# A change to a kernel

A Trainium2 kernel in raw Bass. Each change is traced through the code before it is run; then its result is given, and at the end why.

## The inputs

From the reference program:

~~~python
kernel_name = 'mk_adaln_d1_jaxref_r4_bb4f68'
~~~

The reference program's inputs, by name, type and shape:

~~~text
L0_attn_x: float32 [8, 2048, 256]
L0_attn_Wq: float32 [256, 1024]
L0_attn_Wk: float32 [256, 1024]
L0_attn_Wv: float32 [256, 1024]
L0_attn_Wo: float32 [1024, 256]
L0_attn_Wa: float32 [256, 16]
L0_attn_ba: float32 [16]
L0_ffn_gate_W: float32 [256, 8]
L0_ffn_gate_b: float32 [8]
L0_ffn_expert_W: float32 [8, 256, 256]
L0_ffn_expert_b: float32 [8, 256]
L0_c: float32 [8, 256]
L0_wmod: float32 [256, 1536]
~~~

## The kernel

This version passes the check below. Parts that the changes do not touch are left out, as marked.

~~~python
import concourse.bass as bass
from concourse import mybir
from contextlib import ExitStack
F32 = mybir.dt.float32
F32R = mybir.dt.float32r
ALU = mybir.AluOpType
ACT = mybir.ActivationFunctionType
AX_X = mybir.AxisListType.X
BATCH, SEQ, D = 8, 2048, 256
HEADS, DH = 16, 64
P_DIM = HEADS * DH
EXPERTS = 8
LN_EPS = 1e-5
DEN_EPS = 1e-6
# ... lines 15 to 19 left out
CH = 128
HALF = CH // 2
SLICE = CH // 4
NCH = 4
GT = CH * NCH
NG = BATCH * SEQ // GT
GPB = SEQ // GT
KT = D // 128
PAIRS = HEADS // 2
PT = P_DIM // 128
VW = DH + 1
LO = 32
ROWS = LO + HEADS
ROWS_A = 64
def after(eng, sem, count):
    if isinstance(count, int) and count <= 0:
        return
    eng.wait_ge(sem, count)
def exists(T):
    return not isinstance(T, int) or 0 <= T < NG
def leads(T):
    return isinstance(T, int) and T == -1
# ... lines 42 to 50 stand in the diff
def batch_row(T):
    b = T // GPB if isinstance(T, int) else T >> (GPB.bit_length() - 1)
    return b if isinstance(b, int) else b.with_bounds(min_val=0, max_val=BATCH - 1)
def attention_steps(eng, step):
    for T in (-1, 0, 1):
# ... lines 56 to 61 left out
    for T in (NG - 2, NG - 1):
# ... lines 63 to 68 left out
    for T in range(GPB):
# ... lines 70 to 73 left out
    for T in range(NG - GPB, NG):
        group(T, T % GPB)
def adaln_block(nc, x, Wq, Wk, Wv, Wo, Wa, ba, gate_W, gate_b, expert_W, expert_b, c, wmod, out):
    tokens = x.rearrange("b (g c p) d -> (b g) p c d", p=CH, c=NCH)
    out_tokens = out.rearrange("b (g c p) d -> (b g) p c d", p=CH, c=NCH)
    x1_dram = nc.dram_tensor("x1_dram", [NG, CH, NCH, D], F32, kind="Internal").ap()
    gates_dram = nc.dram_tensor("gates_dram", [2, BATCH, D], F32, kind="Internal").ap()
# ... lines 81 to 87 stand in the diff
    with ExitStack() as ctx:
        def sb(name, shape, dt=F32):
            return ctx.enter_context(nc.sbuf_tensor(name, shape, dt))
        def sem(name):
            return ctx.enter_context(nc.semaphore(name))
        w_names = ["wq", "wk", "wv"]
        w_hi = {n: sb(n + "_hi", [128, KT, P_DIM], F32R) for n in w_names}
        w_lo = {n: sb(n + "_lo", [128, KT, P_DIM], F32R) for n in w_names}
        wo_hi, wo_lo = (sb("wo_" + h, [128, PT, D], F32R) for h in ("hi", "lo"))
        wa = sb("wa", [128, KT, HEADS])
# ... lines 98 to 105 stand in the diff
        half_neg = sb("half_neg", [128, NCH])
        silu_t = sb("silu_t", [128, KT, BATCH])
        x_in = sb("x_in", [128, NCH, D])
# ... lines 109 to 115 left out
        h_hi = [sb(f"h_hi{i}", [128, KT, GT], F32R) for i in range(2)]
        h_lo = [sb(f"h_lo{i}", [128, KT, GT], F32R) for i in range(2)]
        v_sb = sb("v_sb", [128, NCH, HEADS, VW])
# ... lines 119 to 148 stand in the diff
        silu_e = sem("silu_e"); silu_step = sem("silu_step"); silu_ps = sem("silu_ps"); siluT_ready = sem("siluT_ready")
        mod_ps = sem("mod_ps"); mod_ready = sem("mod_ready"); gates_step = sem("gates_step")
        gates_stored = sem("gates_stored"); ga_loaded = sem("ga_loaded"); ba_ready = sem("ba_ready")
        x_loaded = sem("x_loaded"); res_loaded = sem("res_loaded"); x1_stored = sem("x1_stored")
        ln_step = sem("ln_step"); var_ready = sem("var_ready"); rstd_ready = sem("rstd_ready"); xn_ready = sem("xn_ready")
        hT_ps = sem("hT_ps"); h32_ready = sem("h32_ready"); h_hi_ready = sem("h_hi_ready"); h_lo_ready = sem("h_lo_ready")
        z_ps = sem("z_ps"); zb_ready = sem("zb_ready"); z_exp = sem("z_exp"); a_step = sem("a_step"); a_split = sem("a_split"); a_ready = sem("a_ready")
        arow_ps = sem("arow_ps"); az_ready = sem("az_ready")
        lam_step = sem("lam_step"); lam_hi_ready = sem("lam_hi_ready"); lam_ready = sem("lam_ready")
        v_ps = sem("v_ps"); v_ready = sem("v_ready")
        wo_ps = sem("wo_ps"); wo_scaled = sem("wo_scaled"); x1_ready = sem("x1_ready")
        stats_seen = sem("stats_seen")
        q_ps = sem("q_ps"); q_exp = sem("q_exp"); q_neg = sem("q_neg"); q_pos = sem("q_pos"); q_ready = sem("q_ready")
        k_ps = sem("k_ps"); k_exp = sem("k_exp"); k_neg = sem("k_neg"); k_pos = sem("k_pos"); k_ready = sem("k_ready")
        abc_ps = sem("abc_ps"); decay_ready = sem("decay_ready")
        lam_ps = sem("lam_ps"); qs_ready = sem("qs_ready"); lam_end_ready = sem("lam_end_ready")
        s_ps = sem("s_ps"); p_ready = sem("p_ready")
        ktr_ps = sem("ktr_ps"); kd_ready = sem("kd_ready")
        u_ps = sem("u_ps"); state_step = sem("state_step"); entry_clamped = sem("entry_clamped")
        num_ps = sem("num_ps"); den_step = sem("den_step"); o_ready = sem("o_ready")
        oT_ps = sem("oT_ps"); oT_hi_ready = sem("oT_hi_ready"); oT_lo_ready = sem("oT_lo_ready")
# ... lines 170 to 177 stand in the diff
                 (Wk, w_hi["wk"], w_lo["wk"], p_flat[:, 0:W]),
                 (Wo[0:P_DIM // 2], wo_hi[:, 0:PT // 2, :], wo_lo[:, 0:PT // 2, :], wide(x_res[:, :, :], "c d")),
                 (Wo[P_DIM // 2:], wo_hi[:, PT // 2:, :], wo_lo[:, PT // 2:, :], wide(qs_sb[:, :, :], "a n"))]
# ... lines 181 to 186 left out
        def _(sp):
            wm = wmod.rearrange("(k p) n -> p k n", p=128)
            sp.dma_start(c_sb, c).then_inc(small_loaded, 16)
            sp.dma_start(ba2[:, :], ba.partition_broadcast(128)).then_inc(small_loaded, 16)
# ... lines 191 to 197 stand in the diff
                rows = src.rearrange("(k p) n -> p k n", p=128)
                sp.dma_start(raw.rearrange("p (k n) -> p k n", n=src.shape[1]), rows).then_inc(w_loaded[n], 16)
            sp.wait_ge(gates_step, 4)
            sp.dma_start(gates_dram.rearrange("s b d -> b s d"), gates).then_inc(gates_stored, 16)
            sp.wait_ge(gates_stored, 16)
            sp.dma_start(ga[:, :, :], gates_dram[0].partition_broadcast(128)).then_inc(ga_loaded, 16)
            def step(T, s, u):
# ... lines 205 to 208 left out
                if u == 0 and exists(T):
                    if isinstance(T, int) and T == 0:
                        sp.wait_ge(lo_split, WO0 + 1)
# ... lines 212 to 221 left out
        def _(pool):
# ... lines 223 to 252 left out
            def lam_low(T):
                pool.wait_ge(lam_hi_ready, T + 1)
                hi, lo = (lam[at:at + HEADS, :, :].rearrange("r c i -> r (c i)") for at in (0, LO))
                pool.tensor_tensor(lo, lam_row[:, :], hi.bitcast(F32), ALU.subtract).then_inc(lam_ready, 1)
            def add_residual(T, j):
                if j == 0:
                    pool.wait_ge(res_loaded, (T + 1) * 16)
                pool.wait_ge(wo_scaled, T * 2 + j + 1)
                rows = x_res[:, 2 * j:2 * j + 2, :]
                pool.tensor_tensor(rows, rows, xn[:, 2 * j:2 * j + 2, :], ALU.add).then_inc(x1_ready, 1)
# ... lines 263 to 278 stand in the diff
                if leads(T) and u == 4:
                    pool.wait_ge(lo_split, WV + 1)
                    pool.memset(v_sb[:, :, :, DH:VW], 1.0).then_inc(ones_ready, 1)
# ... lines 282 to 288 stand in the diff
        @block.scalar
        def _(act):
            act.wait_ge(small_loaded, 16 * SMALL)
            act.activation(c_e, c_sb, ACT.Exp, scale=-1.0).then_inc(silu_e, 1)
            def split_weight(n):
                _, hi, _, raw = big_w[n]
                act.wait_ge(w_loaded[n], 16)
                act.activation(wide(hi[:, :, :], "k n"), raw, ACT.Copy).then_inc(hi_split, 1)
            def v_out(T, half, ch):
                act.wait_ge(v_ps, T * 8 + half * NCH + ch + 1)
                hs = half * (HEADS // 2)
                act.activation(v_sb[:, ch, hs:hs + HEADS // 2, 0:DH],
                               DENSE[:, :].rearrange("p (h d) -> p h d", d=DH), ACT.Copy).then_inc(v_ready, 1)
            def h_out(T, s, kt):
# ... lines 303 to 306 left out
                act.activation(h32[:, kt, :], DENSE[:, :], ACT.Identity, bias=mod[:, 0, kt, bass.ds(b, 1)],
                               scale=mod[:, 1, kt, bass.ds(b, 1)]).then_inc(h32_ready, 1)
                act.wait_ge(h32_ready, T * 2 + kt + 1)
                act.activation(h_hi[s][:, kt, :], h32[:, kt, :], ACT.Copy).then_inc(h_hi_ready, 1)
            def dense_out(T, s, u, part):
                job, of, so, k = dense_at(T, s, u, part)
                if job == "v":
                    v_out(of, k // NCH, k % NCH)
                if job == "h":
                    h_out(of, so, k)
# ... lines 317 to 354 stand in the diff
                dense_out(T, s, u, 1)
                if leads(T):
                    for n in SPLIT_AT.get(u, ()):
                        split_weight(n)
                if exists(T):
                    n = T * PAIRS + u
                    act.wait_ge(oT_ps, n + 1)
                    act.activation(oT_hi[:, u, :], K[:, :], ACT.Copy).then_inc(oT_hi_ready, 1)
# ... lines 363 to 369 left out
        def _(pe):
            pe.wait_ge(consts_ready, 8)
            pe.wait_ge(silu_step, 3)
            for kt in range(KT):
                mm = pe.transpose(DENSE[:, kt * BATCH:(kt + 1) * BATCH], c_e[:, kt * 128:(kt + 1) * 128],
# ... lines 375 to 392 stand in the diff
            def three_pass(dst, pairs):
                last = len(pairs) - 1
                for n, (s_hi, s_lo, m_hi, m_lo) in enumerate(pairs):
                    pe.matmul(dst, s_hi, m_hi, start=(n == 0), stop=False)
                    pe.matmul(dst, s_hi, m_lo, start=False, stop=False)
                    mm = pe.matmul(dst, s_lo, m_hi, start=False, stop=(n == last))
                return mm
            def project(Tn, sn, p, w, dst, done):
                h, l = h_hi[sn], h_lo[sn]
                cols = slice(p * 128, (p + 1) * 128)
# ... lines 403 to 410 stand in the diff
                for ch in range(NCH):
                    mm = pe.transpose(DENSE[:, ch * CH:(ch + 1) * CH], xn[:, ch, kt * 128:(kt + 1) * 128], ident[:, :])
# ... lines 413 to 418 stand in the diff
                            mm = pe.matmul(DENSE[at:at + SLICE, ch * HEADS:(ch + 1) * HEADS],
                                           h32[:, kt, ch * CH + at:ch * CH + at + SLICE], wa[:, kt, :],
                                           start=(kt == 0), stop=(kt == KT - 1))
# ... lines 422 to 428 stand in the diff
                mm.then_inc(arow_ps, 1)
# ... lines 430 to 445 stand in the diff
                    pe.wait_ge(lo_split, WV + 1)
                pe.wait_ge(h_lo_ready, T * 2 + 2)
                tok = slice(ch * CH, (ch + 1) * CH)
                cols = slice(half * 512, (half + 1) * 512)
                three_pass(DENSE[:, :], [(h_hi[s][:, kt, tok], h_lo[s][:, kt, tok], w_hi["wv"][:, kt, cols],
# ... lines 451 to 457 stand in the diff
                else:
                    pe.wait_ge(wo_scaled, T * 2 + 1)
                for i in range(2):
                    tok = slice((2 * j + i) * CH, (2 * j + i + 1) * CH)
                    mm = three_pass(DENSE[:, i * D:(i + 1) * D],
                                    [(oT_hi[:, pt, tok], oT_lo[:, pt, tok], wo_hi[:, pt, :], wo_lo[:, pt, :])
                                     for pt in range(PT)])
                mm.then_inc(wo_ps, 1)
            def dense_job(T, s, u, part):
                job, of, so, k = dense_at(T, s, u, part)
                if job == "wo":
                    wo_job(of, k)
                if job == "v":
                    v_job(of, so, k // NCH, k % NCH)
                if job == "h":
                    h_job(of, k)
                if job == "z":
                    z_job(of)
                if job == "a":
                    arow_job(of)
            def step(T, s, u):
                n = T * PAIRS + u
# ... lines 480 to 572 stand in the diff
            dve.wait_ge(silu_e, 1)
            dve.tensor_scalar(c_e, c_e, 1.0, None, ALU.add).then_inc(silu_step, 1)
            dve.wait_ge(silu_step, 1)
            dve.reciprocal(c_e, c_e).then_inc(silu_step, 1)
            dve.wait_ge(silu_step, 2)
            dve.tensor_tensor(c_e, c_e, c_sb, ALU.mult).then_inc(silu_step, 1)
            dve.tensor_scalar(ba2[:, :], ba2[:, :], DECAY_BIAS_SHIFT, None, ALU.add).then_inc(ba_ready, 1)
            dve.wait_ge(silu_ps, 1)
# ... lines 581 to 588 stand in the diff
                dve.wait_ge(hi_split, n + 1)
                dve.tensor_tensor(wide(lo[:, :, :], "k n"), raw, wide(hi[:, :, :], "k n").bitcast(F32), ALU.subtract)\
                   .then_inc(lo_split, 1)
            def wo_out(T, s, j):
# ... lines 593 to 598 left out
                dve.tensor_tensor(xn[:, 2 * j:2 * j + 2, :], DENSE[:, :].rearrange("p (c d) -> p c d", d=D), gb,
                                  ALU.mult).then_inc(wo_scaled, 1)
# ... lines 601 to 623 left out
            def sigmoid_step(T, k):
                a, hi, lo = (a_cols[:, :, at:at + HEADS] for at in (ROWS_A, 0, LO))
                if k == 0:
                    dve.wait_ge(z_exp, T + 1)
                    dve.tensor_scalar(a_tok[:, :, :], a_tok[:, :, :], 1.0, None, ALU.add).then_inc(a_step, 1)
                if k == 1:
                    after(dve, arow_ps, T)
                    dve.wait_ge(a_step, T * 3 + 1)
                    dve.reciprocal(a.bitcast(F32), a_tok[:, :, :]).then_inc(a_step, 1)
                if k == 2:
                    dve.wait_ge(a_step, T * 3 + 2)
                    dve.tensor_copy(hi, a.bitcast(F32)).then_inc(a_step, 1)
                if k == 3:
                    dve.wait_ge(a_step, T * 3 + 3)
                    dve.tensor_tensor(lo, a.bitcast(F32), hi.bitcast(F32), ALU.subtract).then_inc(a_split, 1)
                if k == 4:
                    dve.wait_ge(a_split, T + 1)
                    dve.memset(a_cols[0:1, :, 0:ROWS].bitcast(F32), 0.0).then_inc(a_ready, 1)
            def decay_products(T):
                dve.wait_ge(arow_ps, T + 1)
                after(dve, lam_ready, T)
                for ch in range(NCH):
                    tok = slice(ch * CH, (ch + 1) * CH)
                    dve.tensor_tensor_scan(lam_row[:, tok], DENSE[ROWS_A:ROWS_A + HEADS, tok], zero_row[:, :], 1.0,
                                           ALU.mult, ALU.add).then_inc(lam_step, 1)
            def dense_out(T, s, u, part):
                job, of, so, k = dense_at(T, s, u, part)
                if job == "wo":
                    wo_out(of, so, k)
                if job == "z":
# ... lines 654 to 724 stand in the diff
                                    Q[:, :].rearrange("p (c i) -> p c i", i=CH)[:, :, CH - 1:CH]).then_inc(lam_end_ready, 1)
# ... lines 726 to 736 stand in the diff
                if exists(T):
# ... lines 738 to 743 stand in the diff
            mods = SA[:, 0:MOD_A * KT * BATCH].rearrange("p (m k b) -> p m k b", k=KT, b=BATCH)
            for m in range(MOD_A):
                dve.tensor_scalar(mod[:, m, :, :], mods[:, m, :, :], float(m % 2), None, ALU.add)\
                   .then_inc(mod_ready, 1)
            g_ps = SB[0:BATCH, :].rearrange("b (s d) -> b s d", s=2)
            dve.tensor_scalar(gates_sign, g_ps, 0.0, 2.0, ALU.is_ge, ALU.mult).then_inc(gates_step, 1)
            dve.tensor_scalar(gates, g_ps, -1.0, None, ALU.mult).then_inc(gates_step, 1)
# ... lines 751 to 753 left out
            dve.scalar_tensor_tensor(gates, gates_sign, -1.0, gates, ALU.add, ALU.mult).then_inc(gates_step, 1)
            attention_steps(dve, step)
def expert_phase(nc, x1_dram, gates_dram, gate_W, gate_b, expert_W, expert_b, out_tokens, mod, ident, bank):
    EW = EXPERTS * D
    EB = 512 // D
    BLOCKS = 2 * EXPERTS // EB
    EB_ROWS = 2 * LO + EXPERTS
    BLOCK_ADDS = 2 * EB
    with ExitStack() as ctx:
        def sb(name, shape, dt=F32):
            return ctx.enter_context(nc.sbuf_tensor(name, shape, dt))
        def sem(name):
            return ctx.enter_context(nc.semaphore(name))
# ... lines 767 to 786 left out
        comb = [sb(f"comb{i}", [128, NCH, EXPERTS]) for i in range(2)]
        comb_cols = sb("comb_cols", [128, NCH, EB_ROWS], F32R)
# ... lines 789 to 795 stand in the diff
        out_stored = [sem(f"out_stored{i}") for i in range(GPB)]
        ln_step = sem("ln2_step"); var_ready = sem("var2_ready"); rstd_ready = sem("rstd2_ready"); xn_ready = sem("xn2_ready")
        hT_ps = sem("h2T_ps"); h32_ready = sem("h2_32_ready"); h_hi_ready = sem("h2_hi_ready"); h_lo_ready = sem("h2_lo_ready")
# ... lines 799 to 811 left out
        def _(sp):
# ... lines 813 to 841 left out
        def _(pool):
# ... lines 843 to 847 left out
            def result(T, s, pair):
# ... lines 849 to 854 left out
                rows = x1[s][:, 2 * pair:2 * pair + 2, :]
# ... lines 856 to 868 left out
        def _(act):
            def group(T, s):
# ... lines 871 to 882 left out
                for kt in range(KT):
                    act.wait_ge(hT_ps, Tn * 2 + kt + 1)
                    act.activation(h32[:, kt, :], HT[:, :], ACT.Identity, bias=mod[:, 2, kt, bass.ds(b, 1)],
                                   scale=mod[:, 3, kt, bass.ds(b, 1)]).then_inc(h32_ready, 1)
# ... lines 887 to 1124 left out
~~~

## The check

Each version is built for the chip and then run in the instruction-level simulator with its race detector on. The run must end, and the outputs must be finite and agree with the reference within bounds. A version can fail by a data race, a semaphore race, a deadlock, NaN or inf, wrong values, a read of memory that it has not written, or a refusal by the build. The simulator fills memory that was never written with NaN and refuses most reads of bytes that still belong to an earlier tile.

## Change 1, to the kernel above

~~~diff
--- before.py
+++ after.py
@@ -42,9 +42,9 @@
 def unit(T, u, ahead):
     Tn, p = (T, u + ahead) if u + ahead < PAIRS else (T + 1, u + ahead - PAIRS)
     return Tn, p, Tn * PAIRS + p
-DENSE_JOBS = {(0, 0): ("wo", -1, 0), (0, 1): ("wo", -1, 1), (1, 0): ("v", 0, 4), (1, 1): ("v", 0, 5),
-              (2, 0): ("v", 0, 6), (2, 1): ("h", 1, 0), (3, 0): ("v", 0, 7), (3, 1): ("h", 1, 1), (4, 0): ("z", 1, 0),
-              (4, 1): ("v", 1, 0), (5, 0): ("a", 1, 0), (5, 1): ("v", 1, 1), (6, 0): ("v", 1, 2), (7, 0): ("v", 1, 3)}
+DENSE_JOBS = {(0, 0): ("wo", -1, 0), (0, 1): ("wo", -1, 1), (1, 1): ("v", 0, 6), (2, 0): ("v", 0, 7), (2, 1): ("h", 1, 0),
+              (3, 0): ("h", 1, 1), (3, 1): ("v", 1, 0), (4, 0): ("z", 1, 0), (4, 1): ("v", 1, 1), (5, 0): ("a", 1, 0),
+              (5, 1): ("v", 1, 2), (6, 1): ("v", 1, 3), (7, 0): ("v", 1, 4), (7, 1): ("v", 1, 5)}
 def dense_at(T, s, u, part):
     job, ahead, k = DENSE_JOBS.get((u, part), (None, 0, 0))
     return (job, T + ahead, s if ahead == 0 else 1 - s, k) if exists(T + ahead) else (None, T, s, k)
@@ -81,7 +81,9 @@
     with ExitStack() as keep:
         mod = keep.enter_context(nc.sbuf_tensor("mod", [128, 4, KT, BATCH], F32))
         ident = keep.enter_context(nc.sbuf_tensor("ident", [128, 128], F32))
-        bank = [keep.enter_context(nc.psum_tensor(f"bank{i}", [128, 512], F32)) for i in range(8)]
+        bank = [keep.enter_context(nc.psum_tensor(f"bank{i}", [128, 512], F32)) for i in range(5)]
+        pair = keep.enter_context(nc.psum_tensor("bank_pair", [128, 2, 512], F32))
+        bank += [pair, keep.enter_context(nc.psum_tensor("bank7", [128, 512], F32))]
         attention_phase(nc, tokens, Wq, Wk, Wv, Wo, Wa, ba, c, wmod, x1_dram, gates_dram, mod, ident, bank)
         expert_phase(nc, x1_dram, gates_dram, gate_W, gate_b, expert_W, expert_b, out_tokens, mod, ident, bank)
 def attention_phase(nc, tokens, Wq, Wk, Wv, Wo, Wa, ba, c, wmod, x1_dram, gates_dram, mod, ident, bank):
@@ -98,8 +100,8 @@
         ba2 = sb("ba2", [128, HEADS])
         ga = sb("ga", [128, BATCH, D])
         eye4 = sb("eye4", [128, NCH, CH])
-        head_sel = sb("head_sel", [ROWS, HEADS, DH], F32R)
-        head_sel32 = sb("head_sel32", [ROWS, HEADS])
+        head_sel = sb("head_sel", [128, HEADS, DH], F32R)
+        head_sel32 = sb("head_sel32", [128, HEADS])
         zero_row = sb("zero_row", [HEADS, CH])
         bound = sb("bound", [128, NG // 2])
         neg_bound = sb("neg_bound", [128, NG // 2])
@@ -119,30 +121,30 @@
         a_tok = sb("a_tok", [128, NCH, HEADS])
         a_cols = sb("a_cols", [128, NCH, ROWS_A + HEADS], F32R)
         lam_row = sb("lam_row", [HEADS, GT])
-        az = [sb(f"az{i}", [ROWS, NCH, CH], F32R) for i in range(2)]
-        lam = sb("lam", [ROWS, NCH, CH], F32R)
+        az = [sb(f"az{i}", [128, NCH, CH], F32R) for i in range(2)]
+        lam = sb("lam", [128, NCH, CH], F32R)
         oT_hi = sb("oT_hi", [128, PT, GT], F32R)
         oT_lo = sb("oT_lo", [128, PT, GT], F32R)
-        q_sb = sb("q_sb", [128, GT])
-        k_sb = sb("k_sb", [128, GT])
-        positive = sb("positive", [128, GT])
+        qk_sb = sb("qk_sb", [128, 2, GT])
+        q_sb, k_sb = qk_sb[:, 0, :], qk_sb[:, 1, :]
+        q_plus = sb("q_plus", [128, GT])
+        k_plus = sb("k_plus", [128, GT])
         qs_sb = sb("qs_sb", [128, 2, GT])
         lam_end = sb("lam_end", [128, 2, NCH])
         decay = sb("decay", [128, 2, GT])
         p_sb = sb("p_sb", [128, 2, 2, GT])
         kd_sb = sb("kd_sb", [128, NCH, 128])
-        s_mid = sb("s_mid", [128, 2, NCH - 1, 2 * VW])
-        carry = sb("carry", [128, 2, PAIRS, 2 * VW])
+        s_mid = sb("s_mid", [128, 2, NCH - 1, VW])
+        carry = sb("carry", [128, 2, PAIRS, VW])
         den = sb("den", [128, 2, NCH])
         rden = sb("rden", [128, 2, NCH])
         o_sb = sb("o_sb", [128, NCH, 128])
         c_sb, c_e = h32[0:BATCH, 0, 0:D], h32[0:BATCH, 0, D:2 * D]
         gates = kd_sb[0:BATCH, :, :].rearrange("b c n -> b (c n)").rearrange("b (s d) -> b s d", s=2)
         gates_sign = o_sb[0:BATCH, :, :].rearrange("b c n -> b (c n)").rearrange("b (s d) -> b s d", s=2)
-        Q, K, SA, SB, KTR, NUM0, NUM1, DENSE = bank
+        Q, K, SA, SB, KTR, NUM, DENSE = bank
         S = [SA, SB]
-        U = [KTR[:, ch * 2 * VW:(ch + 1) * 2 * VW] for ch in range(NCH - 1)] + [NUM0[:, 0:2 * VW]]
-        NUM = [NUM0, NUM1]
+        U = [KTR[:, ch * VW:(ch + 1) * VW] for ch in range(NCH)]
         wmod_loaded = sem("wmod_loaded"); small_loaded = sem("small_loaded"); w_loaded = [sem(f"w_loaded{i}") for i in range(5)]
         hi_split = sem("hi_split"); lo_split = sem("lo_split")
         consts_ready = sem("consts_ready"); carry_ready = sem("carry_ready"); ones_ready = sem("ones_ready"); fills = sem("fills")
@@ -170,8 +172,8 @@
         def wide(t, dims):
             return t.rearrange(f"p {dims} -> p ({dims})")
         p_flat, v_flat = wide(p_sb[:, :, :, :], "a h n"), wide(v_sb[:, :, :, :], "c h v")
-        carry_flat = wide(carry[:, :, :, :], "a h v")
-        wmod_half = [t[:, 0:KT * 3 * D].rearrange("p (k n) -> p k n", k=KT) for t in (p_flat, carry_flat)]
+        wmod_part = [[t[:, 0:3 * D] for t in (p_flat, p_flat[:, 3 * D:])],
+                     [wide(t[:, :, :], "a n")[:, 0:3 * D] for t in (decay, qk_sb)]]
         W, WO = KT * P_DIM, PT // 2 * D
         WQ, WV, WK, WO0, WO1 = range(5)
         big_w = [(Wq, w_hi["wq"], w_lo["wq"], v_flat[:, 0:W]), (Wv, w_hi["wv"], w_lo["wv"], v_flat[:, W:2 * W]),
@@ -191,7 +193,8 @@
             sp.dma_start(wa[:, :, :], Wa.rearrange("(k p) n -> p k n", p=128)).then_inc(small_loaded, 16)
             sp.dma_start(x_in[:, :, :], tokens[0]).then_inc(x_loaded, 16)
             for half in range(2):
-                sp.dma_start(wmod_half[half], wm[:, :, half * 3 * D:(half + 1) * 3 * D]).then_inc(wmod_loaded, 16)
+                for kt in range(KT):
+                    sp.dma_start(wmod_part[half][kt], wm[:, kt, half * 3 * D:(half + 1) * 3 * D]).then_inc(wmod_loaded, 16)
             for n, (src, _, _, raw) in enumerate(big_w):
                 if n == WK:
                     sp.wait_ge(mod_ps, 1)
@@ -263,16 +266,15 @@
             def step(T, s, u):
                 Ta, _, a = unit(T, u, 2)
                 if exists(Ta):
-                    pool.wait_ge(q_exp, a + 1)
-                    pool.tensor_tensor(q_sb[:, :], positive[:, :], q_sb[:, :], ALU.add).then_inc(q_ready, 1)
+                    pool.wait_ge(k_exp, a + 1)
+                    pool.tensor_tensor(k_sb, k_plus[:, :], k_sb, ALU.add).then_inc(k_ready, 1)
                 if u == 0 and exists(T + 1) and not leads(T):
                     reciprocal_deviation(T + 1)
+                if exists(Ta):
+                    pool.wait_ge(q_exp, a + 1)
+                    pool.tensor_tensor(q_sb, q_plus[:, :], q_sb, ALU.add).then_inc(q_ready, 1)
                 if u == 0 and exists(T - 1):
                     add_residual(T - 1, 0)
-                if exists(Ta):
-                    pool.wait_ge(k_exp, a + 1)
-                    pool.tensor_tensor(k_sb[:, :], positive[:, :], k_sb[:, :], ALU.add).then_inc(k_ready, 1)
-                if u == 0 and exists(T - 1):
                     add_residual(T - 1, 1)
                 if u in (2, 3) and exists(T + 1):
                     h_low(T + 1, 1 - s, u - 2)
@@ -282,7 +284,7 @@
                     pool.wait_ge(ones_ready, 1)
                 if u == 5 and exists(T + 1):
                     if exists(Ta):
-                        pool.wait_ge(k_ready, a + 1)
+                        pool.wait_ge(q_ready, a + 1)
                     lam_low(T + 1)
                     pool.wait_ge(lam_ready, T + 2)
             attention_steps(pool, step)
@@ -317,38 +319,33 @@
                 if job == "a":
                     act.wait_ge(arow_ps, of + 1)
                     after(act, abc_ps, ((of - 1) * PAIRS + PAIRS - 1) * 2)
-                    act.activation(az[so][:, :, :].rearrange("r c i -> r (c i)"), DENSE[0:ROWS, :], ACT.Copy)\
+                    act.activation(az[so][0:ROWS, :, :].rearrange("r c i -> r (c i)"), DENSE[0:ROWS, :], ACT.Copy)\
                        .then_inc(az_ready, 1)
+            def elu_parts(a, x, t, plus, x_ps, x_neg, x_pos, x_exp):
+                act.wait_ge(x_ps, a + 1)
+                act.activation(t, x[:, :], ACT.Relu, scale=-1.0).then_inc(x_neg, 1)
+                act.activation(plus[:, :], x[:, :], ACT.Relu).then_inc(x_pos, 1)
+                act.wait_ge(x_neg, a + 1)
+                act.activation(t, t, ACT.Exp, scale=-1.0).then_inc(x_exp, 1)
             def step(T, s, u):
-                Tb, _, b = unit(T, u, 1)
                 Ta, _, a = unit(T, u, 2)
-                if exists(Tb):
-                    if isinstance(Tb, int) and b == 0:
+                if exists(Ta):
+                    after(act, k_ready, a)
+                    elu_parts(a, K, k_sb, k_plus, k_ps, k_neg, k_pos, k_exp)
+                    after(act, qs_ready, a)
+                    elu_parts(a, Q, q_sb, q_plus, q_ps, q_neg, q_pos, q_exp)
+                dense_out(T, s, u, 0)
+                if exists(Ta):
+                    if isinstance(Ta, int) and a == 0:
                         act.wait_ge(gates_stored, 16)
-                    act.wait_ge(decay_ready, 2 * b + 2)
-                    act.wait_ge(ktr_ps, b + 1)
+                    act.wait_ge(decay_ready, 2 * a + 2)
+                    act.wait_ge(ktr_ps, a + 1)
                     for ch in range(NCH):
                         for hd in range(2):
                             ins = act.activation(kd_sb[:, ch, hd * DH:(hd + 1) * DH],
                                                  KTR[:, ch * CH + hd * DH:ch * CH + (hd + 1) * DH], ACT.Copy,
                                                  scale=decay[:, hd, (ch + 1) * CH - 1:(ch + 1) * CH])
                     ins.then_inc(kd_ready, 1)
-                if exists(Ta):
-                    act.wait_ge(q_ps, a + 1)
-                    after(act, qs_ready, a)
-                    act.activation(q_sb[:, :], Q[:, :], ACT.Relu, scale=-1.0).then_inc(q_neg, 1)
-                    after(act, k_ready, a)
-                    act.activation(positive[:, :], Q[:, :], ACT.Relu).then_inc(q_pos, 1)
-                    act.wait_ge(q_neg, a + 1)
-                    act.activation(q_sb[:, :], q_sb[:, :], ACT.Exp, scale=-1.0).then_inc(q_exp, 1)
-                dense_out(T, s, u, 0)
-                if exists(Ta):
-                    act.wait_ge(k_ps, a + 1)
-                    act.activation(k_sb[:, :], K[:, :], ACT.Relu, scale=-1.0).then_inc(k_neg, 1)
-                    act.wait_ge(q_ready, a + 1)
-                    act.activation(positive[:, :], K[:, :], ACT.Relu).then_inc(k_pos, 1)
-                    act.wait_ge(k_neg, a + 1)
-                    act.activation(k_sb[:, :], k_sb[:, :], ACT.Exp, scale=-1.0).then_inc(k_exp, 1)
                 if u == 4 and exists(T + 1):
                     act.wait_ge(zb_ready, T + 2)
                     act.activation(a_tok[:, :, :], a_tok[:, :, :], ACT.Exp, scale=-1.0).then_inc(z_exp, 1)
@@ -375,18 +372,18 @@
                                   ident[0:BATCH, 0:BATCH])
             mm.then_inc(silu_ps, 1)
             pe.wait_ge(siluT_ready, 1)
-            pe.wait_ge(wmod_loaded, 32)
+            pe.wait_ge(wmod_loaded, 16 * 2 * KT)
             for m, sec in enumerate(SECTION):
                 for kt in range(KT):
                     col = (m * KT + kt) * BATCH
-                    w = wmod_half[sec // 3][:, :, (sec % 3) * D + kt * 128:(sec % 3) * D + (kt + 1) * 128]
+                    cols = slice((sec % 3) * D + kt * 128, (sec % 3) * D + (kt + 1) * 128)
                     for k2 in range(KT):
-                        pe.matmul(SA[:, col:col + BATCH], w[:, k2, :], silu_t[:, k2, :],
+                        pe.matmul(SA[:, col:col + BATCH], wmod_part[sec // 3][k2][:, cols], silu_t[:, k2, :],
                                   start=(k2 == 0), stop=(k2 == KT - 1))
             for g in range(2):
                 for k2 in range(KT):
                     mm = pe.matmul(SB[0:BATCH, g * D:(g + 1) * D], silu_t[:, k2, :],
-                                   wmod_half[g][:, k2, 2 * D:3 * D], start=(k2 == 0), stop=(k2 == KT - 1))
+                                   wmod_part[g][k2][:, 2 * D:3 * D], start=(k2 == 0), stop=(k2 == KT - 1))
             mm.then_inc(mod_ps, 1)
             pe.wait_ge(mod_ready, 3)
             pe.wait_ge(gates_step, 3)
@@ -403,8 +400,8 @@
                 three_pass(dst[:, :], [(w_hi[w][:, kt, cols], w_lo[w][:, kt, cols], h[:, kt, :], l[:, kt, :])
                                        for kt in range(KT)]).then_inc(done, 1)
             def h_job(T, kt):
-                after(pe, v_ready, (T - 1) * 8 + 7 + kt)
                 if kt == 0:
+                    after(pe, v_ready, T * 8)
                     pe.wait_ge(xn_ready, T + 1)
                 else:
                     pe.wait_ge(h32_ready, T * 2 + 1)
@@ -413,6 +410,7 @@
                 mm.then_inc(hT_ps, 1)
             def z_job(T):
                 pe.wait_ge(h32_ready, T * 2 + 2)
+                pe.wait_ge(v_ready, T * 8 + 1)
                 for ch in range(NCH):
                     for kt in range(KT):
                         for at in range(0, CH, SLICE):
@@ -422,7 +420,7 @@
                 mm.then_inc(z_ps, 1)
             def arow_job(T):
                 pe.wait_ge(a_ready, T + 1)
-                pe.wait_ge(v_ready, T * 8 + 1)
+                pe.wait_ge(v_ready, T * 8 + 2)
                 for ch in range(NCH):
                     mm = pe.transpose(DENSE[0:ROWS_A + HEADS, ch * CH:(ch + 1) * CH], a_cols[:, ch, :].bitcast(F32),
                                       ident[:, :])
@@ -430,16 +428,15 @@
             def v_job(T, s, half, ch):
                 n = T * 8 + half * NCH + ch
                 if half == 0 and ch == 0:
+                    pe.wait_ge(h32_ready, T * 2 + 2)
+                elif half == 0 and ch == 1:
                     pe.wait_ge(zb_ready, T + 1)
-                    after(pe, num_ps, ((T - 1) * PAIRS + PAIRS // 2) * 2)
-                elif half == 1 and ch == 0:
-                    after(pe, wo_scaled, T * 2)
-                    after(pe, v_ready, n)
-                elif half == 0 and ch == 1:
+                elif half == 0 and ch == 2:
                     pe.wait_ge(az_ready, T + 1)
                     pe.wait_ge(lam_step, (T + 1) * NCH)
-                elif half == 1 and ch == NCH - 1 and exists(T + 1):
-                    pe.wait_ge(h32_ready, (T + 1) * 2 + 1)
+                elif half == 1 and ch == 2:
+                    after(pe, wo_scaled, T * 2)
+                    pe.wait_ge(v_ready, n)
                 else:
                     pe.wait_ge(v_ready, n)
                 if isinstance(T, int) and T == 0 and n == 0:
@@ -451,7 +448,7 @@
                                           w_lo["wv"][:, kt, cols]) for kt in range(KT)]).then_inc(v_ps, 1)
             def wo_job(T, j):
                 if j == 0:
-                    after(pe, v_ready, T * 8 + (12 if exists(T + 1) else 8))
+                    after(pe, v_ready, T * 8 + (14 if exists(T + 1) else 8))
                     pe.wait_ge(oT_lo_ready, T * PAIRS + PAIRS)
                     if isinstance(T, int) and T == 0:
                         pe.wait_ge(lo_split, WO1 + 1)
@@ -480,93 +477,91 @@
                 Tb, pb, b = unit(T, u, 1)
                 Ta, pa, a = unit(T, u, 2)
                 sa = s if u + 2 < PAIRS else 1 - s
-                if exists(Tb):
-                    pe.wait_ge(q_ready, b + 1)
-                    pe.wait_ge(k_ready, b + 1)
-                    pe.wait_ge(decay_ready, 2 * b + 2)
-                    for ch in range(NCH):
-                        tok = slice(ch * CH, (ch + 1) * CH)
-                        for hd in range(2):
-                            rows = slice(hd * DH, (hd + 1) * DH)
-                            mm = pe.matmul(S[hd][:, tok], k_sb[rows, tok], q_sb[rows, tok], start=True, stop=True)
-                            if ch == NCH - 1:
-                                mm.then_inc(s_ps, 1)
-                    after(pe, state_step, b * 8 - 2)
-                    for ch in range(NCH):
-                        mm = pe.transpose(KTR[:, ch * CH:(ch + 1) * CH], k_sb[:, ch * CH:(ch + 1) * CH], ident[:, :])
-                    mm.then_inc(ktr_ps, 1)
+                sb_ = s if u + 1 < PAIRS else 1 - s
+                head_rows = [slice(hd * DH, (hd + 1) * DH) for hd in range(2)]
+                halves = [slice(half * HALF, (half + 1) * HALF) for half in range(2)]
                 if exists(Ta):
                     pe.wait_ge(h_lo_ready, Ta * 2 + 2)
                     if isinstance(Ta, int) and a == 0:
                         pe.wait_ge(lo_split, WK + 1)
+                    after(pe, oT_lo_ready, a - 2)
+                    project(Ta, sa, pa, "wk", K, k_ps)
                     after(pe, qs_ready, a)
                     project(Ta, sa, pa, "wq", Q, q_ps)
-                dense_job(T, s, u, 0)
-                if exists(Ta):
                     pe.wait_ge(az_ready, Ta + 1)
                     after(pe, p_ready, 2 * a)
                     for hd in range(2):
                         hcol = head_sel[:, 2 * pa + hd, 0:1]
-                        pe.matmul(S[hd][:, :], hcol.to_broadcast([ROWS, 128]),
+                        pe.matmul(S[hd][:, :], hcol.to_broadcast([128, 128]),
                                   az[sa][:, :, :].rearrange("r c i -> r (c i)"),
                                   start=True, stop=True).then_inc(abc_ps, 1)
-                    after(pe, oT_lo_ready, a - 2)
-                    project(Ta, sa, pa, "wk", K, k_ps)
-                if exists(T):
-                    pe.wait_ge(qs_ready, n + 1)
-                    pe.wait_ge(p_ready, 2 * n + 2)
-                    pe.wait_ge(state_step, n * 8 + 8)
-                    after(pe, o_ready, 2 * n)
-                    for ch in range(NCH):
-                        tok = slice(ch * CH, (ch + 1) * CH)
-                        state = carry[:, s, u, :] if ch == 0 else s_mid[:, u % 2, ch - 1, :]
-                        at = (ch % 2) * 2 * VW
-                        pe.matmul(NUM[ch // 2][:, at:at + 2 * VW], qs_sb[:, u % 2, tok], state, start=(ch % 2 == 0), stop=False)
-                    for ch in range(NCH):
-                        for hd in range(2):
-                            at = ((ch % 2) * 2 + hd) * VW
-                            for half in range(2):
-                                rows = slice(half * HALF, (half + 1) * HALF)
-                                keys = slice(0, (half + 1) * HALF)
-                                mm = pe.matmul(NUM[ch // 2][rows, at:at + VW],
-                                               p_sb[keys, u % 2, hd, ch * CH + half * HALF:ch * CH + (half + 1) * HALF],
-                                               v_sb[keys, ch, 2 * u + hd, :], start=False,
-                                               stop=(ch % 2 == 1 and hd == 1))
-                        if ch % 2:
-                            mm.then_inc(num_ps, 1)
+                dense_job(T, s, u, 0)
                 if exists(Ta):
                     pe.wait_ge(lam_ready, Ta + 1)
                     pe.wait_ge(q_pos, a + 1)
                     pe.matmul(Q[:, :], head_sel[:, 2 * pa:2 * pa + 2, :].rearrange("r h d -> r (h d)"),
                               lam[:, :, :].rearrange("r c i -> r (c i)"), start=True, stop=True).then_inc(lam_ps, 1)
-                def states(chunks):
-                    for ch in chunks:
-                        for hd in range(2):
-                            rows = slice(hd * DH, (hd + 1) * DH)
-                            mm = pe.matmul(U[ch][rows, hd * VW:(hd + 1) * VW], kd_sb[:, ch, rows],
-                                           v_sb[:, ch, 2 * pb + hd, :], start=True, stop=True)
-                    mm.then_inc(u_ps, 1)
-                if exists(Tb):
-                    pe.wait_ge(kd_ready, b + 1)
-                    if isinstance(Tb, int) and b == 0:
-                        pe.wait_ge(ones_ready, 1)
-                    pe.wait_ge(v_ready, Tb * 8 + (NCH if pb < PAIRS // 2 else 2 * NCH))
-                    states(range(NCH - 1))
+                    pe.wait_ge(k_ready, a + 1)
+                    after(pe, state_step, a * NCH)
+                    for ch in range(NCH):
+                        mm = pe.transpose(KTR[:, ch * CH:(ch + 1) * CH], k_sb[:, ch * CH:(ch + 1) * CH], ident[:, :])
+                    mm.then_inc(ktr_ps, 1)
                 dense_job(T, s, u, 1)
-                def transpose_o(half):
-                    pe.wait_ge(o_ready, 2 * n + half + 1)
-                    for ch in (2 * half, 2 * half + 1):
-                        mm = pe.transpose(K[:, ch * CH:(ch + 1) * CH], o_sb[:, ch, :], ident[:, :])
-                    return mm
+                def scores_and_state_inputs():
+                    if exists(Ta):
+                        pe.wait_ge(q_ready, a + 1)
+                        pe.wait_ge(decay_ready, 2 * a + 2)
+                    if exists(Tb):
+                        pe.wait_ge(qs_ready, b + 1)
+                        pe.wait_ge(state_step, b * NCH + NCH - 1)
+                        after(pe, o_ready, b)
                 if exists(T):
                     if exists(Ta):
                         pe.wait_ge(k_pos, a + 1)
-                    transpose_o(0)
+                    pe.wait_ge(o_ready, n + 1)
+                    for ch in range(NCH):
+                        if ch == NCH - 1:
+                            scores_and_state_inputs()
+                        mm = pe.transpose(K[:, ch * CH:(ch + 1) * CH], o_sb[:, ch, :], ident[:, :])
+                    mm.then_inc(oT_ps, 1)
+                else:
+                    scores_and_state_inputs()
+                if exists(Ta):
+                    for ch in range(NCH):
+                        tok = slice(ch * CH, (ch + 1) * CH)
+                        for half in range(2):
+                            keys = slice(ch * CH + half * HALF, ch * CH + (half + 1) * HALF)
+                            for hd in range(2):
+                                rows = head_rows[hd]
+                                mm = pe.matmul(S[hd][halves[half], tok], k_sb[rows, keys], q_sb[rows, tok], start=True, stop=True)
+                    mm.then_inc(s_ps, 1)
                 if exists(Tb):
-                    after(pe, o_ready, 2 * b - 1)
-                    states(range(NCH - 1, NCH))
-                if exists(T):
-                    transpose_o(1).then_inc(oT_ps, 1)
+                    for ch in range(NCH):
+                        state = carry[:, sb_, pb, :] if ch == 0 else s_mid[:, pb % 2, ch - 1, :]
+                        for half in range(2):
+                            query = slice(ch * CH + half * HALF, ch * CH + (half + 1) * HALF)
+                            for hd in range(2):
+                                rows = head_rows[hd]
+                                pe.matmul(NUM[halves[half], hd, ch * VW:(ch + 1) * VW], qs_sb[rows, pb % 2, query], state[rows, :],
+                                          start=(ch == 0), stop=False)
+                    pe.wait_ge(p_ready, 2 * b + 2)
+                    for ch in range(NCH):
+                        for hd in range(2):
+                            for half in range(2):
+                                query = slice(ch * CH + half * HALF, ch * CH + (half + 1) * HALF)
+                                mm = pe.matmul(NUM[halves[half], hd, ch * VW:(ch + 1) * VW], p_sb[:, pb % 2, hd, query],
+                                               v_sb[:, ch, 2 * pb + hd, :], start=False, stop=(ch == NCH - 1))
+                    mm.then_inc(num_ps, 1)
+                if exists(Ta):
+                    pe.wait_ge(kd_ready, a + 1)
+                    if isinstance(Ta, int) and a == 0:
+                        pe.wait_ge(ones_ready, 1)
+                    pe.wait_ge(v_ready, Ta * 8 + (NCH if pa < PAIRS // 2 else 2 * NCH))
+                    for ch in range(NCH):
+                        for hd in range(2):
+                            rows = head_rows[hd]
+                            mm = pe.matmul(U[ch][rows, :], kd_sb[:, ch, rows], v_sb[:, ch, 2 * pa + hd, :], start=True, stop=True)
+                    mm.then_inc(u_ps, 1)
             attention_steps(pe, step)
         @block.vector
         def _(dve):
@@ -581,8 +576,8 @@
             dve.tensor_copy(silu_t[:, :, :], DENSE[:, 0:KT * BATCH].rearrange("p (k b) -> p k b", b=BATCH))\
                .then_inc(siluT_ready, 1)
             dve.wait_ge(consts_ready, 8)
-            dve.tensor_copy(head_sel[:, :, :], head_sel32[:, :].unsqueeze(2).to_broadcast([ROWS, HEADS, DH]))
-            for t in (lam, a_cols):
+            dve.tensor_copy(head_sel[:, :, :], head_sel32[:, :].unsqueeze(2).to_broadcast([128, HEADS, DH]))
+            for t in (lam, az[0], az[1], a_cols):
                 dve.memset(t[:, :, :].bitcast(F32), 0.0)
             def split_weight(n):
                 _, hi, lo, raw = big_w[n]
@@ -654,71 +649,42 @@
                     z_out(of)
                 if job == "a":
                     decay_products(of)
-            def chain(Tb, sb_, pb, b, ch, hd):
-                entry = carry[:, sb_, pb, :]
-                nb = pb % 2
-                if ch == 0 and hd == 0:
-                    if sb_ == 0 and not (isinstance(Tb, int) and Tb == 0):
-                        i = Tb >> 1
-                        dve.wait_ge(state_step, (b - PAIRS + 1) * 8)
+            def chain(Ta, sa, pa, a, ch):
+                entry = carry[:, sa, pa, :]
+                na = pa % 2
+                if ch == 0:
+                    if sa == 0 and not (isinstance(Ta, int) and Ta == 0):
+                        i = Ta >> 1
+                        dve.wait_ge(state_step, (a - PAIRS + 1) * NCH)
                         dve.tensor_scalar(entry, entry, bound[:, bass.ds(i, 1)], neg_bound[:, bass.ds(i, 1)],
                                           ALU.min, ALU.max).then_inc(entry_clamped, 1)
-                        dve.wait_ge(entry_clamped, Tb * (PAIRS // 2) - PAIRS + pb + 1)
-                    if isinstance(Tb, int) and b == 0:
+                        dve.wait_ge(entry_clamped, Ta * (PAIRS // 2) - PAIRS + pa + 1)
+                    if isinstance(Ta, int) and a == 0:
                         dve.wait_ge(carry_ready, 1)
-                    dve.wait_ge(lam_end_ready, b + 1)
-                    dve.wait_ge(u_ps, 2 * b + 1)
-                if ch == NCH - 1 and hd == 0:
-                    dve.wait_ge(u_ps, 2 * b + 2)
-                src = entry if ch == 0 else s_mid[:, nb, ch - 1, :]
-                dst = s_mid[:, nb, ch, :] if ch < NCH - 1 else carry[:, 1 - sb_, pb, :]
-                rows = slice(hd * DH, (hd + 1) * DH)
-                cols = slice(hd * VW, (hd + 1) * VW)
+                    dve.wait_ge(lam_end_ready, a + 1)
+                    dve.wait_ge(u_ps, a + 1)
+                src = entry if ch == 0 else s_mid[:, na, ch - 1, :]
+                dst = s_mid[:, na, ch, :] if ch < NCH - 1 else carry[:, 1 - sa, pa, :]
                 if ch:
-                    dve.wait_ge(state_step, b * 8 + ch * 2 + hd - 1)
-                dve.scalar_tensor_tensor(dst[rows, cols], src[rows, cols], lam_end[rows, nb, ch:ch + 1], U[ch][rows, cols],
-                                         ALU.mult, ALU.add).then_inc(state_step, 1)
+                    dve.wait_ge(state_step, a * NCH + ch)
+                dve.scalar_tensor_tensor(dst, src, lam_end[:, na, ch:ch + 1], U[ch], ALU.mult, ALU.add).then_inc(state_step, 1)
             def step(T, s, u):
                 n = T * PAIRS + u
                 Tb, pb, b = unit(T, u, 1)
                 Ta, pa, a = unit(T, u, 2)
-                nb = (u + 1) % 2
                 na = u % 2
-                sb_ = s if u + 1 < PAIRS else 1 - s
-                if exists(Tb):
-                    for hd in range(2):
-                        dve.wait_ge(s_ps, 2 * b + hd + 1)
-                        dve.wait_ge(decay_ready, 2 * b + hd + 1)
-                        dve.tensor_tensor(p_sb[:, nb, hd, :], S[hd][:, :], decay[:, hd, :], ALU.mult)\
-                           .then_inc(p_ready, 1)
+                sa = s if u + 2 < PAIRS else 1 - s
                 if u == 2 and exists(T + 1) and not leads(T):
                     ln_apply(T + 1)
                 if u == 0 and exists(T + 1) and not leads(T):
                     ln_stats(T + 1)
-                dense_out(T, s, u, 0)
                 if exists(Ta):
                     after(dve, kd_ready, a)
                     for hd in range(2):
                         dve.wait_ge(abc_ps, 2 * a + hd + 1)
                         dve.tensor_tensor_scan(decay[:, hd, :], S[hd][:, :], eye4[:, :, :].rearrange("p c i -> p (c i)"),
                                                0.0, ALU.mult, ALU.add).then_inc(decay_ready, 1)
-                if exists(T):
-                    for half in range(2):
-                        dve.wait_ge(num_ps, 2 * n + half + 1)
-                        num = NUM[half][:, 0:4 * VW].rearrange("p (e v) -> p e v", v=VW)
-                        dve.tensor_scalar(den[:, half, :].unsqueeze(2), num[:, :, DH:VW], DEN_EPS, None, ALU.add)\
-                           .then_inc(den_step, 1)
-                        dve.wait_ge(den_step, 4 * n + 2 * half + 1)
-                        dve.reciprocal(rden[:, half, :], den[:, half, :]).then_inc(den_step, 1)
-                        dve.wait_ge(den_step, 4 * n + 2 * half + 2)
-                        dve.tensor_tensor(o_sb[:, 2 * half:2 * half + 2, :].rearrange("p c (h d) -> p (c h) d", d=DH),
-                                          num[:, :, 0:DH], rden[:, half, :].unsqueeze(2).to_broadcast([128, 4, DH]),
-                                          ALU.mult).then_inc(o_ready, 1)
-                for k in range((NCH - 1) * 2):
-                    if exists(Tb):
-                        chain(Tb, sb_, pb, b, k // 2, k % 2)
-                    if u == 4 and exists(T + 1):
-                        sigmoid_step(T + 1, k)
+                dense_out(T, s, u, 0)
                 if exists(Ta):
                     dve.wait_ge(lam_ps, a + 1)
                     dve.tensor_copy(lam_end[:, na, :].unsqueeze(2),
@@ -726,11 +692,8 @@
                     dve.wait_ge(q_ready, a + 1)
                     if isinstance(Ta, int) and a == 0:
                         dve.wait_ge(lo_split, WO1 + 1)
-                    dve.tensor_tensor(qs_sb[:, na, :], Q[:, :], q_sb[:, :], ALU.mult).then_inc(qs_ready, 1)
+                    dve.tensor_tensor(qs_sb[:, na, :], Q[:, :], q_sb, ALU.mult).then_inc(qs_ready, 1)
                 dense_out(T, s, u, 1)
-                if exists(Tb):
-                    for hd in range(2):
-                        chain(Tb, sb_, pb, b, NCH - 1, hd)
                 if leads(T):
                     for k in SPLIT_AT.get(u, ()):
                         split_weight(k)
@@ -738,6 +701,28 @@
                     dve.wait_ge(oT_hi_ready, n + 1)
                     dve.tensor_tensor(oT_lo[:, u, :], K[:, :], oT_hi[:, u, :].bitcast(F32), ALU.subtract)\
                        .then_inc(oT_lo_ready, 1)
+                if exists(Ta):
+                    dve.wait_ge(s_ps, a + 1)
+                    for hd in range(2):
+                        dve.wait_ge(decay_ready, 2 * a + hd + 1)
+                        dve.tensor_tensor(p_sb[:, na, hd, :], S[hd][:, :], decay[:, hd, :], ALU.mult)\
+                           .then_inc(p_ready, 1)
+                if exists(Tb):
+                    dve.wait_ge(num_ps, b + 1)
+                    num = NUM[:, :, 0:NCH * VW].rearrange("p h (c v) -> p h c v", v=VW)
+                    after(dve, oT_ps, b)
+                    dve.tensor_scalar(den[:, :, :].unsqueeze(3), num[:, :, :, DH:VW], DEN_EPS, None, ALU.add)\
+                       .then_inc(den_step, 1)
+                    dve.wait_ge(den_step, 2 * b + 1)
+                    dve.reciprocal(rden[:, :, :], den[:, :, :]).then_inc(den_step, 1)
+                    dve.wait_ge(den_step, 2 * b + 2)
+                    dve.tensor_tensor(o_sb[:, :, :].rearrange("p c (h d) -> p h c d", d=DH), num[:, :, :, 0:DH],
+                                      rden[:, :, :].unsqueeze(3).to_broadcast([128, 2, NCH, DH]), ALU.mult).then_inc(o_ready, 1)
+                for k in range(NCH + 1):
+                    if exists(Ta) and k < NCH:
+                        chain(Ta, sa, pa, a, k)
+                    if u == 4 and exists(T + 1):
+                        sigmoid_step(T + 1, k)
             ln_stats(0)
             ln_apply(0)
             dve.wait_ge(mod_ps, 1)
@@ -789,7 +774,7 @@
         combT = sb("combT", [EB_ROWS, GT], F32R)
         acc = [sb(f"acc{i}", [128, NCH, D]) for i in range(2)]
         Y = bank[0:4]
-        HT, GATE, BIAS = bank[4], bank[5], bank[6:8]
+        HT, GATE, BIAS = bank[4], bank[5][:, 0, :], [bank[5][:, 1, :], bank[6]]
         loaded = sem("e_loaded"); eb_loaded = sem("eb_loaded"); ew_loaded = [sem(f"ew_loaded{i}") for i in range(EXPERTS // EB)]; gb_loaded = sem("gb_loaded"); hi_split = sem("e_hi_split"); lo_split = sem("e_lo_split")
         fills = sem("e_fills")
         x1_loaded = [sem(f"x1_loaded{i}") for i in range(GPB)]
~~~

### Trace

1. Inventory, in diff order.
- `DENSE_JOBS`: new slots for v and h1 on bank DENSE.
- Banks: five singles, `pair` [128,2,512], and bank7.
- `head_sel`, `head_sel32`, `az`, `lam`: 128 partitions.
- `qk_sb`, `q_plus`, `k_plus` replace three buffers. `s_mid`, `carry`: width VW.
- NUM spans two banks; U is four KTR slices.
- `wmod_part`: four pieces, four DMAs.
- Pool: k before q, residual adds together; wait on `q_ready` before `lam_low`.
- ACT: `elu_parts`, kd for pair a.
- PE: wmod count, h/z/a/v/wo waits, rewritten step.
- DVE: `az` memsets, `chain` per chunk, new step order.
- Expert phase: GATE and `BIAS[0]` come from `bank[5]`.

2. Space. PSUM is 5+2+1 = 8 banks, and `Q, K, SA, SB, KTR, NUM, DENSE` unpacks seven objects. SBUF per partition: `positive` goes and two [512] buffers come, +2048 B; `s_mid` 3120 to 1560; `carry` 8320 to 4160. The sum falls by 3672 B. Taller tiles cost nothing more per partition.

3. Wmod staging. Each piece is 768 wide. `p_flat` has 2048, `decay` and `qk_sb` 1024 each. Four DMAs give 64, and the wait is `16 * 2 * KT` = 64, the full total. WK's raw data goes into `p_flat` only after `sp.wait_ge(mod_ps, 1)`. First writes of `decay` wait for `abc_ps`, of k_sb for `k_ps`; both follow the mod matmuls on PE.

4. Do the 128-row operands contain NaN? `head_sel` is copied whole from `head_sel32`, whose fills are left out. `lam` and both `az` are memset whole. ACT then writes `az[so][0:ROWS]` after `arow_ps`, which follows `a_ready`, a later DVE increment. Rows 48..127 are zero against finite selectors, if `head_sel32` is filled whole.

5. DENSE, one period of group T: wo0, wo1, v6, v7, h0, h1, v0, z, v1, a, v2, v3, v4, v5. Each needs the previous reader.
- wo0 of T-1: `T * 8 + 14` with T-1 equals 8T+6, so v5 is out. At the end it is 8.
- v6: `wo_scaled, T * 2` and `v_ready, n`. v7: `v_ready` 8T+7.
- h0 of T+1: `v_ready, T * 8` there is 8T+8. h1: `h32_ready` first half.
- v0: `h32_ready` both halves. z: `v_ready` +1. v1: `zb_ready`. a: `v_ready` +2. v2: `az_ready` and `lam_step`. v3, v4, v5: `v_ready, n`.
Every hand-over is covered.

6. v_sb reuse without the old `num_ps` wait. v0 of T+1 is computed at (3,1). The last NUM read of pair 3 is at u=2 (pb=3), U of pair 3 at u=1. v4 is at (7,0), and pair 7's NUM is at u=6. ACT writes after `v_ps`, and the Trainium skill's TensorE page has matmuls complete in program order, so the reads are over. U's needs: u=2 wants 8T+8, and v7 was issued at (2,0); u=6 wants four of T+1, and v3 is at (6,1), before U. Both can be met.

7. Lead group, T=-1. v0 is now at (3,1) and waits `lo_split, WV + 1`. ACT and DVE do their splits after `dense_out(T, s, u, 1)`. If WV were split at u=3, ACT would stand in `v_out` for ever. Its slot is in `SPLIT_AT`, left out. The former v0 at (4,1) only showed that WV was split by u=3, so this stays open, not a finding.

8. PE step, a=n+2, b=n+1. K project waits `oT_lo_ready` n, so pair n-1 is out. Q project waits `qs_ready` a. abc waits `p_ready` 2a. The lam matmul waits `q_pos`; ACT issues `q_neg` earlier. KTR transposes wait `state_step` 4a, meaning every chain through a-1. O transposes wait `k_pos` and `o_ready` n+1. At the tail, u=6, Ta does not exist: is K protected? `o_ready` n+1 is raised by DVE after `oT_lo` of n-1, which itself waited for `oT_hi_ready`. That closes the tail.

9. First trips. T=-1,u=6: a=0; scores, `s_ps` 1, then `kd_ready` 1, `u_ps` 1, chain raises `state_step` to 4. u=7: b=0, a=1; PE waits `qs_ready` 1 and `state_step` 3, both from the step before; NUM gives `num_ps` 1, DVE gives `o_ready` 1. T=0,u=0: `o_ready` 1 is met, `state_step` 7 is met by pair 1. Middle T=2,u=3: n=19, b=20, a=21; PE waits `state_step` 83 of 84 and `o_ready` 20, both met. Last: u=6 does pair 7's NUM with no Ta, u=7 only transposes.

10. Cycle inside a step? Pool's k needs ACT `k_exp`, then PE transposes; the reciprocal needs DVE's `ln_stats`, first in DVE's u=0; q comes before the residuals, which need wo1 at (0,1). DVE's `oT_lo` needs ACT's `oT_hi`, behind kd, which needs `ktr_ps`, issued before the O transposes. PE's `u_ps` needs `kd_ready` only. No cycle among printed lines.

11. NUM arithmetic and flags. State matmuls for `hd` write only bank `hd`, from row tile 64*hd, so two 64-row tiles never share a bank. `start=(ch == 0)` clears the bank in the two quadrants of that half; chunks 1..3 find clear bits and overwrite; the `p_sb` matmuls add. Scores likewise put head `hd` in S[hd]. Stationary is now all 128 keys: for keys after the query, the scan seeded by `eye4` is zero, and `a_cols[0:1, ...]` set to 0 cuts each chunk, so masked products are 0.

12. State width. U[ch][rows] holds head 0 in partitions 0..63 and head 1 in 64..127, 65 columns; `chain` takes 128 partitions with one lam_end scalar each. Clamp at T=2: waits `state_step` (a-7)*4, pair a-8 done, and `entry_clamped` pa+1. s_mid[a%2] was read by NUM a-2, covered by `num_ps, b + 1`. `p_sb` and `qs_sb` for a were read by NUM a-2, awaited one step before.

13. Operands. The num reads have one PSUM input with h, c, d free dims, three patterns; o_sb output matches "p h c d"; `rden` is in SBUF. o_sb reuse waits `oT_ps, b`. sigmoid k runs 0..4, all five steps.

14. k_sb, q_sb and kd_sb reuse: ACT rewrites k_sb after `k_ps` a+1, which follows scores a-1; q_sb also waits `qs_ready` a; kd_sb waits `ktr_ps` a+1, after U of a-1. `decay` is rescanned after `kd_ready` a. In `lam` at u=5, PE's last read of the old value precedes the O transposes; the lam high write is left out, `lam_low` follows it. GATE and BIAS are plain two-dimensional slices of one bank each.

15. Weighing: nothing printed fails. The riskiest new access is ACT's v0 write into `v_sb` at (3,1), closed by `act.wait_ge(v_ps, T * 8 + half * NCH + ch + 1)` behind in-order matmuls. The residue is the lead group's split slot (a hang) and the fill of `head_sel32`. The forecast is a pass.

Verdict before the run: it passes the check (chance of passing: 77 in 100).

### Result

The version passed the check. It also gave the right result on a Trainium2 chip.

## Why change 1 passed

A near version failed with a data race:

~~~text
RaceCondition: Serialization hazard (Pool instruction with Q7 core 2 writing SBUF partitions 32-47 then Pool instruction with Q7 core 0 writing SBUF partitions 32-47): the earlier instruction is Pool instruction #24 and engine Pool is only synchronized with Pool instructions through #23 when the current instruction issues; two Q7 cores both reading, or both writing, the same 16 SBUF partitions at the same time can corrupt data and hang the Pool engine (seen on trn2 hardware). Make the Pool engine wait for the earlier instruction's completion before it issues the current one.
Earlier instruction:
[cut]
~~~

From that version to this one:

~~~diff
--- before.py
+++ after.py
@@ -282,6 +282,10 @@
                     pool.wait_ge(lo_split, WV + 1)
                     pool.memset(v_sb[:, :, :, DH:VW], 1.0).then_inc(ones_ready, 1)
+                    pool.wait_ge(ones_ready, 1)
                 if u == 5 and exists(T + 1):
+                    if exists(Ta):
+                        pool.wait_ge(q_ready, a + 1)
                     lam_low(T + 1)
+                    pool.wait_ge(lam_ready, T + 2)
             attention_steps(pool, step)
         @block.scalar
~~~

The easiest break is on Pool. `k_sb`, `q_sb` and the `v_sb` memset start at partition 0, so core 2 writes partitions 32-47. `lam_low` writes `lam[at:at + HEADS]` at `LO` = 32, so counted from that start core 0 writes the same 16.

The near version lacks three waits. Its message says Pool was synchronized only through #23 when the later instruction of the pair issued, so #24 might not have completed. The likely pair is the lead memset at u=4 and `lam_low(0)` at u=5: no `exists(Ta)` add runs until u=6. Here `pool.wait_ge(ones_ready, 1)` separates them.

In later groups, change 1 makes the `q_sb` add the last Pool instruction before `lam_low`. It accordingly turns the `k_ready` wait into `pool.wait_ge(q_ready, a + 1)`. The `k_ready` wait by itself would not have covered the `q_sb` add (not run). `pool.wait_ge(lam_ready, T + 2)` covers the way back, core 0 of `lam_low` before core 2 of the next add.

The deciding rule is the message's: Pool must wait for the earlier instruction's completion. The Trainium skill's GPSIMD page agrees that consecutive Pool instructions are no barrier between cores.

The trace in hindsight. The forecast was right. One sentence of step 10 is false as written: PE's `u_ps` does not need `kd_ready` only, since the printed code also waits for `v_ready` and, at `a == 0`, for `ones_ready`. Step 6 had counted the `v_ready` needs, and the `ones_ready` memset runs at u=4 of the lead group, before U of pair 0 at u=6, so no cycle follows. Steps 5, 6, 8 and 9 carry the pass: the DENSE hand-overs, `v_sb` reuse, the bank waits and the counts (83 of 84 at T=2, u=3) recount correctly. The trace missed the Pool hazard: step 1 lists the `q_ready` wait, yet no later step asks which Q7 cores touch partitions 32-47, and step 15 names another access as riskiest. Step 7 rested on the left-out `SPLIT_AT`; the pass settles that the lead group does not hang there. Step 4 rested on the left-out fill of `head_sel32`, and step 14 on the left-out high write of `lam`; the pass showed no fault from either.

To carry over. When a change reorders Pool instructions around one whose operand starts at another partition, check that Pool waits for the completion of the instruction now directly before it, and that the next one waits for it in turn.
